# A change to a kernel

A Trainium2 kernel in Tile for eight cores. Each change is traced through the code before it is run; then its result is given, and at the end why.

## The inputs

From the reference program:

~~~python
kernel_name = 'mk_conv_preact_d2_conv_nhwc512_r2_5e03ec'
_drawn_inputs = setup_float32
def setup_float32(seed: int=0):
    np.random.seed(seed)
    _w = jnp.asarray
    def _rec_inputs():
        import jax
        import jax.numpy as jnp
        _gk = jax.random.key(0)
        x = -0.0003929 + 0.9999 * jax.random.normal(jax.random.fold_in(_gk, 1), (8, 32, 32, 256), jnp.float32)
        return x
    x = _rec_inputs()
    def _L0_conv_setup():
        import jax, jax.numpy as jnp
        import numpy as np
        DIM = 256
        NUM_HEADS = 8
        B, NW, W = (8, 32, 32)
        key = jax.random.key(0)
        k1, k2, k3 = jax.random.split(key, 3)
        x = jax.random.normal(k1, (B, NW, W, DIM), dtype=jnp.float32)
        w_qkv = jax.random.normal(k2, (DIM, 3 * DIM), dtype=jnp.float32) * DIM ** (-0.5)
        w_proj = jax.random.normal(k3, (DIM, DIM), dtype=jnp.float32) * DIM ** (-0.5)
        b_proj = jnp.zeros((DIM,), dtype=jnp.float32)
        return {'x': x, 'w_qkv': w_qkv, 'w_proj': w_proj, 'b_proj': b_proj}
    _L0_conv_all = _L0_conv_setup()
    _L0_conv_in = {k: v for k, v in _L0_conv_all.items() if k in ('w_qkv', 'w_proj', 'b_proj')}
    del _L0_conv_all
    def _L1_conv_setup():
        import jax, jax.numpy as jnp
        import numpy as np
        key = jax.random.key(0)
        k1, k2, k3, k4, k5 = jax.random.split(key, 5)
        B, H, W, C = (4, 32, 32, 256)
        ratio = 8
        d = C // ratio
        x = jax.random.normal(k1, (B, H, W, C), dtype=jnp.float32)
        Wq = jax.random.normal(k2, (C, d), dtype=jnp.float32) * np.sqrt(2.0 / C)
        Wk = jax.random.normal(k3, (C, d), dtype=jnp.float32) * np.sqrt(2.0 / C)
        Wv = jax.random.normal(k4, (C, C), dtype=jnp.float32) * np.sqrt(2.0 / C)
        gamma = jax.random.normal(k5, (1,), dtype=jnp.float32)
        return {'x': x, 'Wq': Wq, 'Wk': Wk, 'Wv': Wv, 'gamma': gamma}
    _L1_conv_all = _L1_conv_setup()
    _L1_conv_in = {k: v for k, v in _L1_conv_all.items() if k in ('Wq', 'Wk', 'Wv', 'gamma')}
    del _L1_conv_all
    return {'x': x, 'L0_conv_w_qkv': _L0_conv_in['w_qkv'], 'L0_conv_w_proj': _L0_conv_in['w_proj'], 'L0_conv_b_proj': _L0_conv_in['b_proj'], 'L1_conv_Wq': _L1_conv_in['Wq'], 'L1_conv_Wk': _L1_conv_in['Wk'], 'L1_conv_Wv': _L1_conv_in['Wv'], 'L1_conv_gamma': _L1_conv_in['gamma']}
def setup_float32(seed=0):
    import zlib
    import numpy as np
    out = dict(_drawn_inputs(seed))
    spreads = {'L0_conv_b_proj': (0.0, 0.1)}
    factors = {}
    for name, (base, spread) in spreads.items():
        noise = np.random.default_rng([zlib.crc32(name.encode()), seed]).standard_normal(out[name].shape)
        drawn = base * np.exp(spread * noise) if base else spread * noise
        out[name] = jnp.asarray(drawn.astype(out[name].dtype))
    for name, factor in factors.items():
        out[name] = (out[name] * factor).astype(out[name].dtype)
    return out
def setup_inputs():
    return {k: jnp.asarray(v).astype(jnp.bfloat16) for k, v in setup_float32(0).items()}
~~~

## The kernel

This version passes the check below.

~~~python
import ml_dtypes
import numpy as np
from concourse import mybir
import concourse.bass as bass
from concourse.libnrt import PhysicalAddress, get_dma_mask_from_physical, logical_to_physical_core_id
BF = mybir.dt.bfloat16
F32 = mybir.dt.float32
U32 = mybir.dt.uint32
ALU = mybir.AluOpType
ACTF = mybir.ActivationFunctionType
AX = mybir.AxisListType
ENG = mybir.EngineType
ALLCORES = ("core_a", "core_b", "hbm")
def input_shard_spec():
    return {"x": (ALLCORES, None, None, None)}
def _consts():
    eye = np.eye(128, dtype=np.float32)
    blk32 = np.kron(np.eye(4), np.ones((32, 32))).astype(np.float32)
    eyex = np.repeat(np.tile(np.eye(32, dtype=np.float32), (4, 1)), 16, axis=1)
    cb = np.concatenate([eye, blk32, eyex], axis=1).astype(ml_dtypes.bfloat16)
    grp = np.kron(np.eye(16), np.ones((8, 8))).astype(np.float32) / (8 * 1024.0)
    e2 = np.zeros((128, 1), np.float32)
    e2[32] = e2[96] = 1.0
    mask = np.kron(np.eye(4), np.ones((32, 1))).astype(np.float32)
    cf = np.concatenate([grp, e2, mask], axis=1).astype(np.float32)
    return cb, cf
def kernel(tc, ins, outs):
    nc = tc.nc
    x, out = ins["x"], outs[0]
    T, C, H = 8, 256, 4
    SCALE = 32 ** -0.5
    xv = x.rearrange("b h w c -> (b h w) c").rearrange("(t p) c -> p t c", p=128)
    ov = out.rearrange("b h w c -> b (h w) c").rearrange("b (t p) c -> p b t c", p=128)
    cb, cf = _consts()
    cb_d = nc.inline_tensor(cb, name="const_bf")
    cf_d = nc.inline_tensor(cf, name="const_f32")
    with tc.sbuf_pool(name="sb", bufs=1) as sb, tc.sbuf_pool(name="wk", bufs=3) as wk, \
            tc.manual_schedule(engines={ENG.PE}):
        x_sb = sb.tile([128, T, C], BF, name="x_sb")
        wqkv = sb.tile([128, 2, 768], BF, name="wqkv")
        wpr = sb.tile([128, 8, 256], BF, name="wpr")
        wq1 = sb.tile([128, 2, 2, 64], BF, name="wq1")
        wk1 = sb.tile([128, 2, 2, 64], BF, name="wk1")
        wv1 = sb.tile([128, 2, 256], BF, name="wv1")
        cbt = sb.tile([128, 768], BF, name="cbt")
        cft = sb.tile([128, 133], F32, name="cft")
        b_bc = sb.tile([128, 256], BF, name="b_bc")
        gam = sb.tile([128, 1], BF, name="gam")
        gamf = sb.tile([128, 1], F32, name="gamf")
        ident, bones, eyex = cbt[:, 0:128], cbt[:, 128:256], cbt[:, 256:768]
        hones = cbt[:, 128:256].rearrange("p (h k) -> p h k", k=32)[:, :, 0]
        grpm, e2c, hmask = cft[:, 0:128], cft[:, 128:129], cft[:, 129:133]
        warm = sb.tile([128, 512], BF, name="warm")
        ones1 = sb.tile([128, 1], BF, name="ones1")
        vbd = [sb.tile([128, 16, 128, 2], BF, name=f"vbd{i}") for i in range(2)]
        kbd = [sb.tile([128, 32, 4, 32], BF, name=f"kbd{i}") for i in range(2)]
        v1 = sb.tile([128, T, 257], BF, name="v1")
        x1 = sb.tile([128, T, 2, 129], BF, name="x1")
        xb = sb.tile([128, T, C], F32, name="xb")
        nc.sync.dma_start(out=x_sb[:, 0:4], in_=xv[:, 0:4])
        nc.scalar.dma_start(out=x_sb[:, 4:8], in_=xv[:, 4:8])
        nc.sync.dma_start(out=cbt[:, 0:128], in_=cb_d[:, 0:128])
        nc.scalar.dma_start(out=cft[:], in_=cf_d[:, :])
        nc.sync.dma_start(out=wqkv[:], in_=ins["L0_conv_w_qkv"].rearrange("(k p) d -> p k d", p=128))
        nc.scalar.preload_act_table_set("natural_log_exp_and_others")
        nc.vector.memset(warm[:].bitcast(U32), 0)
        nc.vector.memset(ones1[:], 1.0)
        nc.gpsimd.memset(wq1[:].bitcast(U32), 0)
        nc.gpsimd.memset(wk1[:].bitcast(U32), 0)
        for i in range(2):
            nc.gpsimd.memset(vbd[i][:].bitcast(U32), 0)
        nc.gpsimd.memset(v1[:, :, 256:257], 1.0)
        nc.gpsimd.memset(x1[:, :, :, 128:129], 1.0)
        nc.sync.dma_start(out=cbt[:, 128:768], in_=cb_d[:, 128:768])
        nc.sync.dma_start(out=b_bc[:], in_=ins["L0_conv_b_proj"][:].unsqueeze(0).broadcast_to([128, 256]))
        for h in range(H):
            nc.sync.dma_start(out=wpr[32 * h:32 * h + 32], in_=ins["L0_conv_w_proj"].rearrange("(q d) c -> d q c", d=32))
        nc.sync.dma_start(out=wv1[:], in_=ins["L1_conv_Wv"].rearrange("(k p) d -> p k d", p=128))
        for r in range(2):
            nc.sync.dma_start(out=wq1[:, :, r, 0:32], in_=ins["L1_conv_Wq"].rearrange("(k p) d -> p k d", p=128))
            nc.sync.dma_start(out=wk1[:, :, r, 0:32], in_=ins["L1_conv_Wk"].rearrange("(k p) d -> p k d", p=128))
        nc.sync.dma_start(out=gam[:], in_=ins["L1_conv_gamma"][:].unsqueeze(0).broadcast_to([128, 1]))
        for t in (0, 1, 2, 3, 4, 5):
            nc.gpsimd.tensor_tensor(out=xb[:, t], in0=x_sb[:, t], in1=b_bc[:], op=ALU.add)
        nc.gpsimd.tensor_copy(gamf[:], gam[:])
        def heat(wps, n):
            for i in range(n):
                nc.tensor.matmul(wps[:], lhsT=warm[:, 0:128], rhs=warm[:], start=True, stop=True)
        def gn_stats(g, pool, tag, fill):
            st = sb.tile([128, 4], F32, name=f"st{tag}")
            nc.vector.tensor_scalar(out=st[:, 0:2], in0=g[:, :, 128], scalar1=-1.0, scalar2=None, op0=ALU.mult)
            for ck in range(2):
                junk = wk.tile([128, 128], BF, name="junk")
                nc.vector.scalar_tensor_tensor(out=junk[:], in0=g[:, ck, 0:128], scalar=1.0, in1=ident, op0=ALU.mult,
                                               op1=ALU.mult, accum_out=st[:, 2 + ck:3 + ck])
            fill(0)
            pg = pool.tile([128, 4], F32, name="pg", tag="pa" if tag == "a" else "ps")
            nc.tensor.matmul(pg[:], lhsT=grpm, rhs=st[:], start=True, stop=True)
            fill(1)
            nm = sb.tile([128, 2], F32, name=f"nm{tag}")
            nc.vector.tensor_copy(nm[:], pg[:, 0:2])
            m2 = sb.tile([128, 2], F32, name=f"m2{tag}")
            nc.vector.tensor_tensor(out=m2[:], in0=nm[:], in1=nm[:], op=ALU.mult)
            var = sb.tile([128, 2], F32, name=f"var{tag}")
            nc.vector.scalar_tensor_tensor(out=var[:], in0=pg[:, 2:4], scalar=1e-5, in1=m2[:], op0=ALU.add, op1=ALU.subtract)
            lnv = sb.tile([128, 2], F32, name=f"lnv{tag}")
            nc.scalar.activation(out=lnv[:], in_=var[:], func=ACTF.Ln)
            rstd = sb.tile([128, 2], F32, name=f"rstd{tag}")
            nc.scalar.activation(out=rstd[:], in_=lnv[:], func=ACTF.Exp, scale=-0.5)
            nb = sb.tile([128, 1], F32, name=f"nb{tag}")
            nc.scalar.activation(out=nb[:], in_=nm[:, 1:2], func=ACTF.Copy, scale=rstd[:, 1:2])
            return rstd, nm, nb
        def norm_evac(hT, psT, stats):
            rstd, nm, nb = stats
            for ck, hf, e in ((0, 0, "v"), (1, 0, "a"), (0, 1, "v"), (1, 1, "v")):
                sl = slice(hf * 512, hf * 512 + 512)
                if e == "v":
                    nc.vector.tensor_scalar(out=hT[:, ck, sl], in0=psT[ck][hf][:], scalar1=nm[:, ck:ck + 1],
                                            scalar2=rstd[:, ck:ck + 1], op0=ALU.add, op1=ALU.mult)
                else:
                    nc.scalar.activation(out=hT[:, ck, sl], in_=psT[ck][hf][:], func=ACTF.Identity, scale=rstd[:, ck:ck + 1], bias=nb[:])
        hT = sb.tile([128, 2, 1024], BF, name="hT")
        kT = sb.tile([128, 2, 1024], BF, name="kT")
        vT = [sb.tile([128, 16, 32, 2], BF, name=f"vT{i}") for i in range(2)]
        vX = [sb.tile([128, 16, 32, 2], BF, name=f"vX{i}") for i in range(2)]
        qT = sb.tile([128, 2, 1024], BF, name="qT")
        oT = [sb.tile([128, 8, 2, 16, 4], BF, name=f"oT{i}") for i in range(2)]
        h1T = sb.tile([128, 2, 1024], BF, name="h1T")
        q_aug = sb.tile([128, 1024], BF, name="q_aug")
        kS = sb.tile([128, 1024], BF, name="kS")
        with tc.psum_pool(name="psA", bufs=4, reuse_waits="tile") as ps:
            wps = ps.tile([128, 512], F32, name="wps", tag="pa")
            heat(wps, 6)
            g0 = ps.tile([128, 2, 129], F32, name="g0", tag="pa")
            xps = [[ps.tile([128, 512], BF, name=f"xT{ck}{hf}", tag="ps") for hf in range(2)] for ck in range(2)]
            for t in range(T):
                for ck in range(2):
                    blk = x_sb[:, t, ck * 128:ck * 128 + 128]
                    nc.tensor.matmul(g0[:, ck, 0:128], lhsT=blk, rhs=blk, start=(t == 0 and ck == 0), stop=(t == T - 1), skip_group_check=True)
                    nc.tensor.matmul(g0[:, ck, 128:129], lhsT=blk, rhs=ones1[:], start=False, stop=(t == T - 1), skip_group_check=True)
            def fill0(k):
                for t in range(T):
                    nc.tensor.transpose(xps[k][t // 4][:, t % 4 * 128:t % 4 * 128 + 128], x_sb[:, t, k * 128:k * 128 + 128], ident)
                if k:
                    heat(wps, 5)
            norm_evac(hT, xps, gn_stats(g0, ps, "a", fill0))
            def proj(base, hg, hf):
                p = ps.tile([128, 512], F32, name="pq", tag="pa")
                for ck in range(2):
                    nc.tensor.matmul(p[:], lhsT=wqkv[:, ck, base + hg * 128:base + hg * 128 + 128],
                                     rhs=hT[:, ck, hf * 512:hf * 512 + 512], start=(ck == 0), stop=(ck == 1))
                return p
            def evac(o, i, e):
                if e == "a":
                    nc.scalar.copy(out=o, in_=i)
                else:
                    nc.vector.tensor_copy(o, i)
            def v_unit(hg, hf, e):
                p = proj(512, hg, hf)
                evac(vT[hg][:, hf * 8:hf * 8 + 8].rearrange("p w k v -> p w v k"),
                     p[:].rearrange("p (w v k) -> p w v k", v=2, k=32), e)
            def v_block(hg):
                nc.vector.transpose(out=vX[hg][:].rearrange("p w k v -> p (w k v)").bitcast(F32),
                                    in_=vT[hg][:].rearrange("p w k v -> p (w k v)").bitcast(F32))
                for h in range(H):
                    (nc.sync, nc.gpsimd)[h % 2].dma_start(out=vbd[hg][32 * h:32 * h + 32, :, 32 * h:32 * h + 32, :], in_=vX[hg][32 * h:32 * h + 32])
            def k_unit(hg, hf, e):
                evac(kT[:, hg, hf * 512:hf * 512 + 512], proj(256, hg, hf)[:], e)
            def q_unit(hg, hf, e):
                evac(qT[:, hg, hf * 512:hf * 512 + 512], proj(0, hg, hf)[:], e)
            def k_mask(hg, w0, nw, hs=range(H)):
                kk = kT[:, hg, w0 * 32:(w0 + nw) * 32].rearrange("p (w k) -> p w k", k=32)
                for h in hs:
                    nc.vector.tensor_scalar(out=kbd[hg][:, w0:w0 + nw, h], in0=kk, scalar1=hmask[:, h:h + 1], scalar2=None, op0=ALU.mult)
            B = [dict() for _ in range(4)]
            def S(b):
                hg, w0 = b // 2, (b % 2) * 16
                s = B[b]["s"] = ps.tile([128, 32, 16], F32, name="s", tag="ps")
                for g in range(16):
                    w = w0 + g
                    nc.tensor.matmul(s[:, :, g], lhsT=kbd[hg][:, w].rearrange("p h k -> p (h k)"), rhs=qT[:, hg, w * 32:w * 32 + 32],
                                     start=(g == 0), stop=False, skip_group_check=True)
            def MX(b):
                m = B[b]["m"] = wk.tile([128, 16], BF, name="m")
                nc.vector.tensor_reduce(out=m[:], in_=B[b]["s"][:].rearrange("p q g -> p g q"), axis=AX.X, op=ALU.max, apply_transpose=True, negate=True)
            def DD(b):
                D = B[b]["D"] = wk.tile([128, 32, 16], BF, name="D")
                nc.vector.tensor_tensor(out=D[:], in0=eyex.rearrange("p (q g) -> p q g", g=16),
                                        in1=B[b]["m"][:].unsqueeze(1).broadcast_to([128, 32, 16]), op=ALU.mult)
            def DM(b):
                nc.tensor.matmul(B[b]["s"][:].rearrange("p a b -> p (a b)"), lhsT=bones, rhs=B[b]["D"][:].rearrange("p a b -> p (a b)"),
                                 start=False, stop=True, skip_group_check=True)
            def EX(b):
                PT = B[b]["PT"] = wk.tile([128, 512], BF, name="PT")
                nc.scalar.activation(out=PT[:], in_=B[b]["s"][:].rearrange("p a b -> p (a b)"), func=ACTF.Exp, scale=SCALE)
            def RS(b):
                s2 = B[b]["s"][:].rearrange("p a b -> p (a b)")
                for c in range(4):
                    nc.tensor.matmul(s2[:, 4 * c:4 * c + 4], lhsT=B[b]["PT"][:, 128 * c:128 * c + 128], rhs=hones, start=True, stop=True)
            def RI(b):
                ri = B[b]["rc"] = wk.tile([128, 16], BF, name="rc")
                with nc.allow_low_precision("softmax denominators"):
                    nc.vector.reciprocal(ri[:], B[b]["s"][:].rearrange("p a b -> p (a b)")[:, 0:16])
            def PO(b):
                B[b]["o"] = ps.tile([128, 512], F32, name="o", tag="ps")
            def RB(b, n=0):
                r = B[b]["r"] = ps.tile([128, 512], F32, name="r", tag="pa" if b < 2 else "ps")
                heat(r, n)
                for c in range(4):
                    for h in range(H):
                        nc.tensor.matmul(r[32 * h:32 * h + 32, 128 * c:128 * c + 128],
                                         lhsT=B[b]["rc"][:, 4 * c + h:4 * c + h + 1].broadcast_to([128, 32]), rhs=ident, start=True, stop=True)
            def CP(b):
                rinv = B[b]["ri"] = wk.tile([128, 512], BF, name="rinv")
                nc.scalar.copy(out=rinv[:], in_=B[b]["r"][:])
            def LN(b):
                r = B[b]["r"] = ps.tile([128, 512], F32, name="r", tag="ps")
                nc.tensor.matmul(r[:], lhsT=bones, rhs=B[b]["PT"][:], start=True, stop=True)
                lnr = wk.tile([128, 512], F32, name="lnr")
                nc.scalar.activation(out=lnr[:], in_=r[:], func=ACTF.Ln)
                rinv = B[b]["ri"] = wk.tile([128, 512], F32, name="rinvf")
                nc.scalar.activation(out=rinv[:], in_=lnr[:], func=ACTF.Exp, scale=-1.0)
            def PV(b):
                hg, w0 = b // 2, (b % 2) * 16
                o = B[b]["o"]
                o3 = o[:].rearrange("p (q g) -> p q g", g=16)
                p3 = B[b]["PT"][:].rearrange("p (q g) -> p q g", g=16)
                for g in range(16):
                    w = w0 + g
                    nc.tensor.matmul(o3[:, :, g], lhsT=vbd[hg][:, w // 2, :, w % 2], rhs=p3[:, :, g], start=True, stop=True)
            def OE(b):
                hg, hf = b // 2, b % 2
                nc.vector.tensor_tensor(out=oT[hg][:, :, hf].rearrange("p ql g qh -> p qh ql g"),
                                        in0=B[b]["o"][:].rearrange("p (qh ql g) -> p qh ql g", ql=8, g=16),
                                        in1=B[b]["ri"][:].rearrange("p (qh ql g) -> p qh ql g", ql=8, g=16), op=ALU.mult)
            PP = {}
            def PR(hg):
                pp = PP[hg] = [None] * H
                for h in (2, 3, 0, 1):
                    pp[h] = ps.tile([128, 256], F32, name="pp", tag=("pa", "ps")[hg])
                for h in range(2, H if hg else 2):
                    nc.tensor.matmul(PP[hg][h][:], lhsT=ident, rhs=x_sb[:, 4 * hg + h, :], start=True, stop=False, skip_group_check=True)
                    nc.tensor.matmul(PP[hg][h][:], lhsT=ident, rhs=b_bc[:], start=False, stop=False, skip_group_check=True)
            def PJ(hg):
                for q in range(8):
                    for h in range(H):
                        pr = slice(32 * h, 32 * h + 32)
                        nc.tensor.matmul(PP[hg][h][:], lhsT=oT[hg][pr, q].rearrange("p f g qh -> p (f g qh)"), rhs=wpr[pr, q, :],
                                         start=(q == 0 and (h < 2 or hg == 0)), stop=(q == 7), skip_group_check=True)
            def XE(hg):
                for h in (0, 2, 1, 3):
                    t = 4 * hg + h
                    dst = x1[:, t, :, 0:128]
                    src = PP[hg][h][:].rearrange("p (k c) -> p k c", k=2)
                    if h >= 2 and hg:
                        nc.scalar.copy(out=dst, in_=src)
                    else:
                        nc.vector.tensor_tensor(out=dst, in0=src, in1=xb[:, t].rearrange("p (k c) -> p k c", k=2), op=ALU.add)
            G1 = {}
            def GN2(hg):
                if hg == 0:
                    G1["g"] = ps.tile([128, 2, 129], F32, name="g1", tag="pa")
                for t in (4 * hg, 4 * hg + 2, 4 * hg + 1, 4 * hg + 3):
                    for ck in range(2):
                        nc.tensor.matmul(G1["g"][:, ck, :], lhsT=x1[:, t, ck, 0:128], rhs=x1[:, t, ck, :], start=(t == 0 and ck == 0),
                                         stop=(t == T - 1), skip_group_check=True)
            with tc.manual_schedule(engines={ENG.DVE, ENG.Activation}):
                k_unit(0, 0, "a")
                q_unit(0, 0, "a")
                k_mask(0, 0, 16)
                k_unit(0, 1, "a")
                v_unit(0, 0, "a")
                S(0)
                k_mask(0, 16, 16, (0, 1))
                MX(0)
                v_unit(0, 1, "a")
                q_unit(0, 1, "a")
                k_mask(0, 16, 16, (2,))
                DD(0)
                k_mask(0, 16, 16, (3,))
                k_unit(1, 0, "a")
                DM(0)
                EX(0)
                v_block(0)
                S(1)
                MX(1)
                v_unit(1, 0, "a")
                k_mask(1, 0, 16, (0,))
                v_unit(1, 1, "a")
                DD(1)
                k_mask(1, 0, 16, (1,))
                v_block(1)
                q_unit(1, 0, "a")
                k_mask(1, 0, 16, (2, 3))
                k_unit(1, 1, "a")
                RS(0)
                DM(1)
                EX(1)
                RI(0)
                q_unit(1, 1, "a")
                S(2)
                k_mask(1, 16, 16)
                RB(0)
                MX(2)
                CP(0)
                RS(1)
                RI(1)
                S(3)
                DD(2)
                PO(0)
                PV(0)
                MX(3)
                DM(2)
                EX(2)
                RB(1)
                CP(1)
                PO(1)
                PV(1)
                DD(3)
                DM(3)
                EX(3)
                OE(0)
                LN(2)
                PO(2)
                PV(2)
                OE(1)
                RS(3)
                RI(3)
                PO(3)
                PV(3)
                RB(3)
                CP(3)
                PR(0)
                OE(2)
                PJ(0)
                PR(1)
                OE(3)
                XE(0)
                PJ(1)
                GN2(0)
                XE(1)
                GN2(1)
            x1ps = [[ps.tile([128, 512], BF, name=f"x1T{ck}{hf}", tag=("ps", "pa")[hf]) for hf in range(2)] for ck in range(2)]
            wp1 = ps.tile([128, 512], F32, name="wp1", tag="pa")
            def fill1(k):
                for t in range(T):
                    nc.tensor.transpose(x1ps[k][t // 4][:, t % 4 * 128:t % 4 * 128 + 128], x1[:, t, k, 0:128], ident)
                if k:
                    heat(wp1, 6)
            norm_evac(h1T, x1ps, gn_stats(G1["g"], ps, "b", fill1))
        SCH = [(128 * i, 128) for i in range(8)]
        NS = len(SCH)
        mine = [sb.tile([128, n // 128, C], BF, name=f"mine{c}") for c, (i0, n) in enumerate(SCH)]
        every = [sb.tile([128, 8, n // 128, C], BF, name=f"every{c}") for c, (i0, n) in enumerate(SCH)]
        with tc.psum_pool(name="psS", bufs=2, reuse_waits="tile") as psS, tc.psum_pool(name="psB", bufs=2, reuse_waits="tile") as psB:
            negm = sb.tile([128, 8], BF, name="negm")
            pm = sb.tile([128, 2], F32, name="pm")
            PT1 = [wk.tile([128, 8, 128], BF, name="PT1") for c in range(8)]
            def KQ(w1, dst, c0, c1, q, parts, tag="st"):
                p = psB.tile([128, 512], F32, name="pk", tag=tag)
                for ck in range(2):
                    nc.tensor.matmul(p[:, 0:c1 - c0], lhsT=w1[:, ck].rearrange("p r c -> p (r c)"), rhs=h1T[:, ck, c0:c1], start=(ck == 0), stop=(ck == 1))
                n = (c1 - c0) // len(parts)
                for i, e in enumerate(parts):
                    o, src = dst[:, c0 + i * n:c0 + i * n + n], p[:, i * n:i * n + n]
                    if q and e == "a":
                        nc.scalar.activation(out=o, in_=src, func=ACTF.Identity, bias=e2c)
                    elif q:
                        nc.vector.tensor_scalar(out=o, in0=src, scalar1=e2c, scalar2=None, op0=ALU.add)
                    else:
                        evac(o, src, e)
            VP = {}
            def VM(i, ts):
                if i not in VP:
                    VP[i] = psS.tile([128, 4, 256], F32, name="s1")
                for t in ts:
                    for ck in range(2):
                        nc.tensor.matmul(VP[i][:, t, :], lhsT=h1T[:, ck, (4 * i + t) * 128:(4 * i + t) * 128 + 128], rhs=wv1[:, ck, :],
                                         start=(ck == 0), stop=(ck == 1))
            def VE(i, t0, n, e):
                dst, src = v1[:, 4 * i + t0:4 * i + t0 + n, 0:256], VP[i][:, t0:t0 + n]
                if e == "a":
                    nc.scalar.activation(out=dst, in_=src, func=ACTF.Copy, scale=gamf[:])
                else:
                    nc.vector.tensor_scalar(out=dst, in0=src, scalar1=gamf[:], scalar2=None, op0=ALU.mult)
            SS = {}
            def S1(it):
                s = SS[it] = psS.tile([128, 1024], F32, name="s1")
                for hf in range(2):
                    pr = slice(64 * hf, 64 * hf + 64)
                    nc.tensor.matmul(s[:, hf * 512:hf * 512 + 512], lhsT=kS[pr, it * 128:it * 128 + 128],
                                     rhs=q_aug[pr, hf * 512:hf * 512 + 512], start=True, stop=True)
            def M1(it):
                nc.vector.tensor_reduce(out=negm[:, it:it + 1], in_=SS[it][:], axis=AX.X, op=ALU.max, negate=True)
            def S0(hf):
                s = psB.tile([128, 512], F32, name="s0", tag="b")
                if hf == 0:
                    SS[0] = s
                pr = slice(64 * hf, 64 * hf + 64)
                nc.tensor.matmul(s[:], lhsT=kS[pr, 0:128], rhs=q_aug[pr, hf * 512:hf * 512 + 512], start=True, stop=True)
                nc.vector.tensor_reduce(out=pm[:, hf:hf + 1], in_=s[:], axis=AX.X, op=ALU.max, negate=True)
                if hf:
                    nc.vector.tensor_tensor(out=negm[:, 0:1], in0=pm[:, 0:1], in1=pm[:, 1:2], op=ALU.min)
            def MR(it):
                sl = slice(it * 128, it * 128 + 128)
                mr = SS[it][:, 0:128]
                nc.tensor.matmul(mr, lhsT=negm[:, it:it + 1].broadcast_to([128, 128]), rhs=ident, start=True, stop=True)
                for r in range(2):
                    nc.scalar.copy(out=kS[64 * r + 32:64 * r + 33, sl], in_=mr[64 * r + 32:64 * r + 33, :])
            def ST(it):
                st = [psB.tile([128, 4, 128], F32, name="st", tag="st") for r in range(2)]
                for i in range(4):
                    for r in range(2):
                        jt = 4 * r + i
                        pr = slice(64 * r, 64 * r + 64)
                        nc.tensor.matmul(st[r][:, i, :], lhsT=q_aug[pr, jt * 128:jt * 128 + 128], rhs=kS[pr, it * 128:it * 128 + 128],
                                         start=True, stop=True)
                for r in range(2):
                    nc.scalar.activation(out=PT1[it][:, 4 * r:4 * r + 4, :], in_=st[r][:], func=ACTF.Exp)
            PO = {}
            def PV1(it):
                po = PO[it] = psB.tile([128, 257], F32, name="po", tag="b")
                for jt in range(T):
                    nc.tensor.matmul(po[:], lhsT=PT1[it][:, jt, :], rhs=v1[:, jt, :], start=(jt == 0), stop=(jt == T - 1))
            def Y(it):
                po = PO[it]
                ri = wk.tile([128, 1], F32, name="ri")
                nc.vector.reciprocal(ri[:], po[:, 256:257])
                nc.vector.scalar_tensor_tensor(out=mine[it][:, 0].rearrange("p (k c) -> p k c", k=2),
                                               in0=po[:, 0:256].rearrange("p (k c) -> p k c", k=2), scalar=ri[:],
                                               in1=x1[:, it, :, 0:128], op0=ALU.mult, op1=ALU.add)
            with tc.manual_schedule(engines={ENG.DVE, ENG.Activation}):
                KQ(wq1, q_aug, 0, 512, True, "a")
                KQ(wk1, kS, 0, 256, False, "v", "b")
                KQ(wq1, q_aug, 512, 1024, True, "a")
                VM(0, (0,))
                S0(0)
                VM(0, (1, 2))
                S0(1)
                VM(0, (3,))
                VE(0, 0, 4, "a")
                VM(1, (0, 1, 2, 3))
                MR(0)
                KQ(wk1, kS, 256, 512, False, "a", "b")
                VE(1, 0, 4, "v")
                S1(1)
                ST(0)
                M1(1)
                S1(2)
                KQ(wk1, kS, 512, 1024, False, "a", "b")
                PV1(0)
                MR(1)
                M1(2)
                ST(1)
                S1(3)
                M1(3)
            for it in range(8):
                if it < 6:
                    MR(it + 2)
                if it:
                    PV1(it)
                if it < 6:
                    ST(it + 2)
                if it < 4:
                    S1(it + 4)
                    M1(it + 4)
                Y(it)
        with tc.collective(replica_groups=[list(range(8))], shared_outs=[e[:] for e in every], sems=NS) as cc:
            for arm in tc.SwitchCoreId([ENG.Pool, ENG.SP], n=512):
                rank = arm.logical % 8
                if rank == 0:
                    cc.wait_entry_barrier(synchronizes=[])
                    for c, (i0, n) in enumerate(SCH):
                        t0, nt = i0 // 128, n // 128
                        nc.sync.dma_start(out=ov[:, 0, t0:t0 + nt], in_=mine[c][:])
                        cc.wait_inc(cc.sems[c], 3 * 16 + 4 * 8, acquire=[every[c][:]])
                        for i in range(nt):
                            nc.sync.dma_start(out=ov[:, 1:8, t0 + i], in_=every[c][:, 1:8, i])
                    continue
                dst = logical_to_physical_core_id(arm.logical - rank, arm.node_id_4, trn_type="TRN2")
                pa = PhysicalAddress.from_phys(dst, node_id=arm.node_id_4)
                mask = get_dma_mask_from_physical(arm.pa.phys, dst)
                for c in range(NS):
                    cc.remote_dma(every[c][:, rank], mine[c][:], remote_sem=cc.sems[c], pid=pa.pnc,
                                  routing_id=pa.rid, dma_engine_mask=mask)
~~~

## The check

Each version is built for the chip and then run in the instruction-level simulator with its race detector on. The run must end, and the outputs must be finite and agree with the reference within bounds. A version can fail by a data race, a semaphore race, a deadlock, NaN or inf, wrong values, a read of memory that it has not written, or a refusal by the build. The simulator fills memory that was never written with NaN and refuses most reads of bytes that still belong to an earlier tile. Tile gives a tile its slot at its first write; tiles of one tag take their slots in the order in which the code first writes them, while other ready work may be reordered; a deadlock over slots is found when the kernel is built.

## Change 1, to the kernel above

~~~diff
--- before.py
+++ after.py
@@ -370,22 +370,25 @@
                     else:
                         evac(o, src, e)
             VP = {}
-            def VM(i, ts):
-                if i not in VP:
-                    VP[i] = psS.tile([128, 4, 256], F32, name="s1")
+            def VM(ts, pool=None, tag=None):
+                if pool is not None:
+                    p = pool.tile([128, len(ts) if tag else 4, 256], F32, name="pv" if tag else "s1", tag=tag or "s1")
+                    for i, t in enumerate(ts):
+                        VP[t] = (p, i)
                 for t in ts:
                     for ck in range(2):
-                        nc.tensor.matmul(VP[i][:, t, :], lhsT=h1T[:, ck, (4 * i + t) * 128:(4 * i + t) * 128 + 128], rhs=wv1[:, ck, :],
+                        nc.tensor.matmul(VP[t][0][:, VP[t][1], :], lhsT=h1T[:, ck, t * 128:t * 128 + 128], rhs=wv1[:, ck, :],
                                          start=(ck == 0), stop=(ck == 1))
-            def VE(i, t0, n, e):
-                dst, src = v1[:, 4 * i + t0:4 * i + t0 + n, 0:256], VP[i][:, t0:t0 + n]
+            def VE(t, n, e):
+                p, i = VP[t]
+                dst, src = v1[:, t:t + n, 0:256], p[:, i:i + n]
                 if e == "a":
                     nc.scalar.activation(out=dst, in_=src, func=ACTF.Copy, scale=gamf[:])
                 else:
                     nc.vector.tensor_scalar(out=dst, in0=src, scalar1=gamf[:], scalar2=None, op0=ALU.mult)
             SS = {}
             def S1(it):
-                s = SS[it] = psS.tile([128, 1024], F32, name="s1")
+                s = SS[it] = psS.tile([128, 1024], F32, name="s1", tag="s1")
                 for hf in range(2):
                     pr = slice(64 * hf, 64 * hf + 64)
                     nc.tensor.matmul(s[:, hf * 512:hf * 512 + 512], lhsT=kS[pr, it * 128:it * 128 + 128],
@@ -433,32 +436,43 @@
                 KQ(wq1, q_aug, 0, 512, True, "a")
                 KQ(wk1, kS, 0, 256, False, "v", "b")
                 KQ(wq1, q_aug, 512, 1024, True, "a")
-                VM(0, (0,))
+                KQ(wk1, kS, 256, 512, False, "v", "b")
                 S0(0)
-                VM(0, (1, 2))
+                VM((0, 1), psB, "st")
                 S0(1)
-                VM(0, (3,))
-                VE(0, 0, 4, "a")
-                VM(1, (0, 1, 2, 3))
+                VE(0, 2, "a")
+                VM((2, 3, 6, 7), psS)
+                VE(2, 2, "v")
                 MR(0)
-                KQ(wk1, kS, 256, 512, False, "a", "b")
-                VE(1, 0, 4, "v")
                 S1(1)
+                M1(1)
                 ST(0)
-                M1(1)
+                VE(6, 2, "a")
+                VM((4, 5), psB, "b")
+                VE(4, 2, "v")
+                MR(1)
                 S1(2)
-                KQ(wk1, kS, 512, 1024, False, "a", "b")
-                PV1(0)
-                MR(1)
                 M1(2)
                 ST(1)
+                PV1(0)
+                MR(2)
                 S1(3)
                 M1(3)
-            for it in range(8):
+                PV1(1)
+                ST(2)
+                MR(3)
+                Y(0)
+                KQ(wk1, kS, 512, 1024, False, "a", "b")
+                S1(4)
+                M1(4)
+                ST(3)
+                Y(1)
+                S1(5)
+                M1(5)
+            for it in range(2, 8):
                 if it < 6:
                     MR(it + 2)
-                if it:
-                    PV1(it)
+                PV1(it)
                 if it < 6:
                     ST(it + 2)
                 if it < 4:
~~~

### Trace

1. The hunks in order.
 - Hunk 1 rewrites `VM`. It takes a tuple of row tiles, an optional pool and tag, and records `VP[t] = (p, i)`. Tiles are `[128, 2, 256]` F32 "pv" in `psB`, or `[128, 4, 256]` "s1" in `psS`.
 - `VE(t, n, e)` reads `p[:, i:i + n]` and writes `v1[:, t:t + n, 0:256]`. `S1` names tag "s1" explicitly.
 - Hunk 2 reorders the manual block. The second key projection moves up and goes to DVE, the third moves down, and `PV1(1)`, `MR(2)`, `MR(3)`, `ST(2)`, `ST(3)`, `S1(4)`, `S1(5)`, `M1(4)`, `M1(5)`, `Y(0)` and `Y(1)` move in.
 - The tail loop becomes `range(2, 8)` with `PV1(it)` unconditional.

2. Do the new tiles fit PSUM? A "pv" tile is 2·256·4 = 2048 bytes, one bank, the same as the `[128, 512]` F32 tiles of tags "st" and "b". `psB` holds 2 tags × 2 = 4 banks. The "s1" tiles are 4·256·4 = 4096 bytes, two banks, × 2 slots = 4 banks. The total is 8 of 8, the PSUM size the Trainium skill gives. No matmul output straddles a bank: slot index 1 covers bytes 1024–2047 and index 2 starts the second bank.

3. Are the `VP` indices right? `VM((0, 1), psB, "st")` gives VP[0]=(p,0), VP[1]=(p,1). `VE(0, 2, "a")` reads p[:,0:2] into v1[:,0:2]. `VM((2, 3, 6, 7), psS)` gives 2→0, 3→1, 6→2, 7→3. `VE(2, 2, "v")` reads 0:2 into v1[:,2:4], and `VE(6, 2, "a")` reads 2:4 into v1[:,6:8]. `VM((4, 5), psB, "b")` and `VE(4, 2, "v")` fill v1[:,4:6]. The lhsT `h1T[:, ck, t * 128:t * 128 + 128]` uses the absolute t, as 4·i+t did. All eight row tiles are covered once, each before `PV1(0)`. Column 256 still comes from the memset.

4. Can two accumulation groups in one bank harm each other? In "pv", t=0 runs ck 0,1 with start then stop, and only then does t=1 start. The skill's PSUM page says `first_mm` clears bits over the bank, not data, so the finished sum of t=0 stays. No group is open when the second start fires.

5. Slots of tag "st", in write order: KQ q 0:512, KQ q 512:1024, pv(0,1), ST(0) twice, ST(1) twice, and so on. The pv tile needs the first KQ's ACT evacuation, issued earlier. ST(0) needs the second KQ's evacuation and `VE(0, 2, "a")`; on ACT both stand before MR(0)'s copies and ST(0)'s Exp. ST(1) needs ST(0)'s two Exps, also earlier. There is no cycle here.

6. Slots of tag "b": KQ k 0:256, KQ k 256:512, S0(0), S0(1), pv(4,5), po0, po1, KQ k 512:1024, then po2 to po7.
 - S0(0) and S0(1) need the two DVE evacuations, both placed before them on DVE.
 - S0(0)'s tile lives on as `SS[0]` until MR(0)'s copies; S0(1)'s tile frees after its reduce. pv(4,5) and po0 therefore find slots, since MR(0) is earlier on PE and ACT.
 - po1 needs pv(4,5) read by `VE(4, 2, "v")`, which is earlier on DVE than M1(2).
 - The late KQ meets po0 and po1 both live. It needs `Y(0)`, written just above it. Y(0) on DVE follows M1(3), whose S1(3) is earlier on PE, and needs PV1(0), also earlier on PE. This closes.
 - po2 needs either the KQ evacuation on ACT or Y(1); both precede. In the loop, PV1(4) takes a slot freed by Y(2), two trips earlier.

7. Slots of tag "s1": the VM tile, S1(1), S1(2), S1(3), S1(4), S1(5), S1(6), S1(7). S1(2) needs the VM tile released, that is VE(2) on DVE and VE(6) on ACT, both above it; VE(6) follows ST(0)'s Exp, whose inputs are earlier on PE. S1(3) needs S1(1)'s tile, last read by MR(1)'s copies, before S1(2). S1(4) needs MR(2) and S1(5) needs MR(3); both are printed above. In the loop at it=2, MR(4) precedes S1(6); at it=3, MR(5) precedes S1(7). Closed by these orders.

8. Does a late key projection erase the maxima rows? `KQ(wk1, kS, 512, 1024, ...)` writes all 128 partitions of columns 512:1024, rows 32 and 96 included. MR(0)–MR(3) wrote columns 0:512 only, and MR(4) (columns 512:640) comes at it=2, after the KQ. The early `KQ(wk1, kS, 256, 512, ...)` precedes MR(2) at 256:384 and MR(3). Rows 32 and 96 are zero beforehand because `wk1` columns 32:64 are memset, so each S1 sees unshifted scores.

9. Does every S1 read keys already written? S1(1) reads 128:256 from the first KQ. S1(2) and S1(3) read 256:512 from the second. S1(4) and S1(5) read 512:768, after the late KQ. S0 reads columns 0:128 and q_aug by halves; both query projections precede S0(0). Each S1(it) stands before MR(it), and M1(it) before MR(it): 1, 2, 3 in the block; 4 and 5 in the block against MR in the loop; 6 and 7 from it=2,3 against MR at it=4,5.

10. Counts over the whole section. MR: 0–3, then 4–7 at it=2..5. ST: 0–3, then 4–7. S1: 1–5, then 6, 7. PV1: 0, 1, then 2–7. Y: 0, 1, then 2–7. None is missed or doubled, so every `mine[c]` is written once before the collective.

11. `PT1` comes from `wk` with bufs=3, eight tiles of one name. If they share three slots, ST(3) needs PV1(0) done, and PV1(0) precedes it on PE. At it=2, ST(4) needs PV1(1); at it=5, ST(7) needs PV1(4). Each is earlier, so no slot cycle arises. `ri` has three slots and is consumed inside Y.

12. Bank conflicts. The two Y reads of po0 and po1 touch banks that PE may soon reuse, through slot releases that Tile orders. VE(2) on DVE and VE(6) on ACT read one tile, but in its first and second bank. ST's two row tiles write separate st tiles, and S1's halves write separate banks, so TensorE row tiles never share one.

13. Operand legality. `tensor_copy` from PSUM to bf16 SBUF on DVE is a read from PSUM, which the skill allows at any dtype. The DVE `VE` uses the F32 per-partition `gamf` with a PSUM input and an SBUF output. GpSimd gains no PSUM operand.

14. Weighing. The riskiest new access is the late KQ taking tag "b" while po0 and po1 are live; `Y(0)` just above it closes that. The next is its overwrite of kS rows 32 and 96, closed by MR(4) being issued only at it=2. No fault remains, so the forecast is that the build accepts this version and its outputs match.

Verdict before the run: it passes the check (chance of passing: 92 in 100).

### Result

The version passed the check.

## Why change 1 passed

A near version deadlocked:

~~~text
concourse.bass_interp.DeadlockException: Deadlock detected!
Tile pk_896 (needed by I-897, InstMatmult from kernel.py::362) is waiting for a slot of tag 'b' of pool 'psB' (bufs=2); all of that tag's slots are held by po_856, po_872.
If the tiles on a line above must be live at the same time, raise bufs= for their tag or give some of them another tag.
Core 0, ins I-898, InstMatmult from kernel.py::362 deadlocked waiting for instruction I-897, InstMatmult from kernel.py::362 to start in instruction I-898
Core 0, ins I-899, InstTensorCopy from kernel.py::155 deadlocked waiting for instruction I-898, InstMatmult from kernel.py::362 to complete in instruction I-899
[cut]
~~~

From that version to this one:

~~~diff
--- before.py
+++ after.py
@@ -462,18 +462,21 @@
                 ST(2)
                 MR(3)
+                Y(0)
                 KQ(wk1, kS, 512, 1024, False, "a", "b")
                 S1(4)
                 M1(4)
-                Y(0)
+                ST(3)
                 Y(1)
+                S1(5)
+                M1(5)
             for it in range(2, 8):
-                PV1(it)
-                if it < 7:
-                    ST(it + 1)
                 if it < 6:
                     MR(it + 2)
-                if it < 5:
-                    S1(it + 3)
-                    M1(it + 3)
+                PV1(it)
+                if it < 6:
+                    ST(it + 2)
+                if it < 4:
+                    S1(it + 4)
+                    M1(it + 4)
                 Y(it)
         with tc.collective(replica_groups=[list(range(8))], shared_outs=[e[:] for e in every], sems=NS) as cc:
~~~

The tightest place is the late `KQ(wk1, kS, 512, 1024, False, "a", "b")`. Its `pk` tile needs a slot of tag "b" in `psB` (bufs=2). `PV1(0)` and `PV1(1)` stand above it, so `po0` and `po1` hold both slots, and each is released only after its `Y` has read it. `Y(0)` now stands directly above the KQ. What `Y(0)` needs, `PV1(0)` on PE and the DVE work up to `M1(3)`, is earlier too, so it can finish and free a slot.

The near version had KQ, `S1(4)`, `M1(4)`, `Y(0)`. Under `tc.manual_schedule`, PE, DVE and Activation keep the written order. `Y(0)` on DVE stood behind `M1(4)`, which needs `S1(4)`, which stands behind the KQ on PE and reads the `kS` columns the KQ produces. The KQ waited for a slot that only `Y(0)` or `Y(1)` could free. The message says so: `pk_896` waits on tag 'b', held by `po_856, po_872`; these are likely `po0` and `po1`.

The rule comes from the message and the code's orders: a tile's first write must not need a slot whose release is ordered behind that write. The same diff also moves `MR`, `ST`, `S1` and `M1`; moving `Y(0)` alone was not run.

The trace in hindsight. Step 6 decided it: it lists tag "b" in write order, finds `po0` and `po1` both live at the late KQ, and closes on `Y(0)`, "written just above it". The near version's message confirms that this was the binding slot.

The recounts agree: 4 + 4 = 8 PSUM banks; eight each of `MR`, `ST`, `PV1` and `Y`; `ST(3)` reusing the `PT1` slot behind `PV1(0)`. No step rested on left-out lines.

The pass settles the slot orders of steps 5, 7 and 11 and, for the simulator, the values behind step 3. Step 12's bank argument stays unproved on a chip.

To carry over. When a projection that borrows a two-slot PSUM tag moves below two accumulators of that tag, check that one accumulator's last reader depends on nothing ordered behind the projection, by data or by the order of any engine that is fixed by hand.
